# A change to a kernel

A Trainium2 kernel in raw Bass for eight cores. Each change is traced through the code before it is run; then its result is given, and at the end why.

## The inputs

From the reference program:

~~~python
kernel_name = 'mk_sandwich_d1_jaxref_r8_15f12c'
~~~

The reference program's inputs, by name, type and shape, before any split over the cores:

~~~text
L0_attn_x: float32 [4, 1024, 128]
L0_attn_Wqkv_w: float32 [384, 128]
L0_attn_Wqkv_b: float32 [384]
L0_attn_gn_w: float32 [128]
L0_attn_gn_b: float32 [128]
L0_attn_out_w: float32 [128, 128]
L0_attn_out_b: float32 [128]
L0_ffn_Wqkv: float32 [6, 128, 3072]
L0_ffn_q_scale: float32 [6, 64]
L0_ffn_k_scale: float32 [6, 64]
L0_ffn_Wo: float32 [6, 1024, 128]
L0_ffn_ln_g: float32 [6, 128]
L0_ffn_ln_b: float32 [6, 128]
L0_ffn_W1: float32 [6, 128, 682]
L0_ffn_b1: float32 [6, 682]
L0_ffn_W2: float32 [6, 341, 128]
L0_ffn_b2: float32 [6, 128]
~~~

## The kernel

This version passes the check below. Parts that the changes do not touch are left out, as marked.

~~~python
from contextlib import ExitStack
import numpy as np
import concourse.bass as bass
from concourse import mybir
F32 = mybir.dt.float32
F32R = mybir.dt.float32r
BF16 = mybir.dt.bfloat16
ALU = mybir.AluOpType
ACT = mybir.ActivationFunctionType
AX = mybir.AxisListType
B, S, D = 4, 1024, 128
P = 128
DEPTH = 6
HEADS, DH, WIN = 16, 64, 32
INNER = HEADS * DH
HALF = DH // 2
HID = int(D * 4 * 2 / 3)
HCH = [(c, min(128, HID - c)) for c in range(0, HID, 128)]
CH = len(HCH)
# ... lines 20 to 24 left out
TILES = 5
L = TILES * P
# ... lines 27 to 32 left out
QUADS = 4
QH = HEADS // QUADS
QC = QH * DH
UL = TILES * QUADS
UNITS = DEPTH * UL
WINDOWS = P // WIN
GK = 2 * WIN
VC = 2 * (DH + 1)
WINDOW_SLOTS = (3, 2, 3, 2, 2)
K_LAG, V_LAG, QT_LAG, S_LAG, MAX_LAG, EXP_LAG, PT_LAG, O_LAG, NORM_LAG, OT_LAG, Y_LAG, YW_LAG = (
    1, 1, 2, 3, 4, 4, 5, 5, 6, 6, 7, 8)
RAW_RING, V_RING, ROT_RING, NORM_RING, Q_RING, SCORE_RING, PROB_RING, PT_RING, O_RING = 3, 4, 3, 2, 2, 2, 2, 2, 2
STORE_TURNS = 2
CHUNKS = [range(0, 2), range(2, 4), range(4, 5)]
NCH = len(CHUNKS)
FT = max(len(c) for c in CHUNKS) * P
FTT = FT // P
def chunk_slot(f):
    l, c = divmod(f, NCH)
    return l * UL + (CHUNKS[c][-1] + 1) * QUADS - 1 + (Y_LAG if f == DEPTH * NCH - 1 else YW_LAG)
CHUNK_AT = {chunk_slot(f): f for f in range(DEPTH * NCH)}
RESULT_SLOTS = {stage: [UNITS + n for n in slots] for stage, slots in (
    ("straighten", (4, 7, 11)), ("transpose", (5, 8, 11)), ("stats", (7, 8, 12)), ("sum", (8, 8, 12)))}
SLOTS = RESULT_SLOTS["sum"][-1] + 1
def chunk_of_tile(t):
    return next(c for c, tiles in enumerate(CHUNKS) if t in tiles)
def kernel_program(nc, x, wkv_t, bkv, wq_t, bq, gn_w, gn_b, wo_t, bo,
                   Wqkv, q_scale, k_scale, Wo, ln_g, ln_b, W1, b1, W2, b2,
                   rotary, band, ident_dram, block_in, seam_in, v_dram, out):
    with ExitStack() as ctx:
        def sb(name, shape, dtype=F32):
            return ctx.enter_context(nc.sbuf_tensor(name, shape, dtype))
        def sem(name):
            return ctx.enter_context(nc.semaphore(name))
        def sems(names):
            return [sem(name) for name in names.split()]
# ... lines 69 to 74 left out
        QK_PS, VP_PS, QT_PS, SO_PS, Y_PS, F_PS = bank[0], bank[1], bank[2], bank[3:5], bank[5][:, 0:P], bank[6:8]
# ... lines 76 to 81 left out
        X = sb("X", [P, WIN + L + 1])
        Y = sb("Y", [P, L + 1])
        resid = sb("resid", [P, ALL_TILES, D])
        ident = sb("ident", [P, P])
# ... lines 86 to 109 left out
        cssq = sb("cssq", [P, 2])
        gstat = sb("gstat", [P, 5])
        wqk = sb("wqk", [P, QUADS, 2, QC])
        wqk_hi = sb("wqk_hi", [P, 2, QUADS, 2, QC], F32R)
# ... lines 114 to 120 stand in the diff
        w2 = sb("w2", [P, 2, CH, D])
        fcols = sb("fcols", [P, 2, 3 + 2 * CH])
        xw = sb("xw", [P, 2, 2, P], F32R)
        band_sb = sb("band_sb", [P, TILES, WINDOWS, GK])
        masks = sb("masks", [P, TILES, WINDOWS, GK], BF16)
        one_hot = sb("one_hot", [P, WIN], BF16)
        square = sb("square", [P, 2 * QH, DH])
        sumsq = sb("sumsq", [P, ROT_RING, 2, 2 * QH])
# ... lines 129 to 138 left out
        rsum = sb("rsum", [P, O_RING, 2, 2])
        pT = sb("pT", [P, PT_RING, 2, P])
        o_sb = sb("o_sb", [P, O_RING, 2, 2, DH])
        oT = sb("oT", [P, O_RING, 2 * P])
        fstat = sb("fstat", [P, FTT, 6])
# ... lines 144 to 149 stand in the diff
        hidden = sb("hidden", [P, CH, FT])
        straight = xnT[:, 0:2 * FT].rearrange("p (a n) -> p a n", a=2)
        result_sb = xn[:, 0:TILES, :]
        ident_in, kv_in, consts_in, memory_set, out_stored = sems(
            "ident_in kv_in consts_in memory_set out_stored")
        ffn_in = sems("ffn_in_even ffn_in_odd")
# ... lines 156 to 162 stand in the diff
        tables_set, w_high, w_split, xw_high, xw_ready = sems(
            "tables_set w_high w_split xw_high xw_ready")
        ln_parts_done, ln_mv_done, ln_var_done, ln_rs_done = sems("ln_parts_done ln_mv_done ln_var_done ln_rs_done")
        (a_xn, a_xnT_ps, a_xnT, a_kv_ps, a_kv, a_state_ps, a_state, a_q_ps, a_q, a_ctx_ps, a_ctx) = sems(
            "a_xn a_xnT_ps a_xnT a_kv_ps a_kv a_state_ps a_state a_q_ps a_q a_ctx_ps a_ctx")
        (a_mean_ps, a_mean, a_sq, a_var_ps, a_var, a_rs, a_scale, a_shift, a_gn) = sems(
            "a_mean_ps a_mean a_sq a_var_ps a_var a_rs a_scale a_shift a_gn")
        a_out_ps, a_out, a_ln2, a_x1, a_xn2, a_xn2T_ps, a_x = sems("a_out_ps a_out a_ln2 a_x1 a_xn2 a_xn2T_ps a_x")
        proj_done, v_done, qkT_done, s_done, pT_done, o_done, oT_done, y_done = sems(
            "proj_done v_done qkT_done s_done pT_done o_done oT_done y_done")
        square_done, v_kept, qk_kept, exp_done, o_kept, pT_kept = sems(
            "square_done v_kept qk_kept exp_done o_kept pT_kept")
        sin_done, rot_done, qcos_done, qsum_done, ssq_done, max_done, shift_done, rsum_done, norm_done, y_written = sems(
# ... lines 176 to 193 stand in the diff
        TABLE_SLOTS = (10, 12, 13, 14, 17)
        def pieces(n, slots):
            return [divmod(i, 2) for i, slot in enumerate(slots) if slot == n % UL]
        def wait(eng, semaphore, count):
            if count > 0:
                eng.wait_ge(semaphore, count)
        def unit(n, lag):
            return n - lag if 0 <= n - lag < UNITS else None
# ... lines 202 to 205 left out
        def chunk(n, lag):
            return CHUNK_AT.get(n - lag)
        def result(n, stage):
            return next((c for c, slot in enumerate(RESULT_SLOTS[stage]) if slot == n), None)
        def f_ps(f):
            return F_PS if f < DEPTH * NCH - 1 else SO_PS
        def chunk_columns(f):
            tiles = CHUNKS[f % NCH]
            return tiles[0] * P, len(tiles)
        LN_CALLS = {"x": 0, ("out", 0): 2, ("x1", 0): 3, ("out", 1): 4, ("x1", 1): 5} | {
# ... lines 216 to 220 left out
        def _(sp):
            def row(v, n):
                return v.rearrange("(a n) -> a n", a=1).broadcast_to([P, n])
            def col(v):
                return v.rearrange("(n a) -> n a", a=1)
# ... lines 226 to 229 left out
            sp.dma_start(ident[:], ident_dram).then_inc(ident_in, 16)
            load_x(1)
            for dst, src in ((wkv_sb[:], wkv_t), (wq_sb[:], wq_t), (bkv_sb[:], row(bkv, 2 * D)), (cols[:, 0:1], col(bq))):
                sp.dma_start(dst, src).then_inc(kv_in, 16)
            for dst, src in (
                (block[:], block_in), (cols[:, 1:2], col(gn_w)), (cols[:, 2:3], col(gn_b)), (wout_sb[:], wo_t),
# ... lines 236 to 278 stand in the diff
                sp.wait_ge(v_kept, u + 1)
                sp.dma_start(v_dram[j, :, WIN + t * P:WIN + (t + 1) * P, :].rearrange("g n c -> n g c"),
                             raw[:, u % RAW_RING].rearrange("p g c d -> p g (c d)")).then_inc(done, 16)
            def lay_values(u):
                t, j = u % UL // QUADS, u % QUADS
                done, _ = laid(u)
                sp.wait_ge(*stored(u))
                wait(sp, o_done, u - V_RING + 1)
                for g in range(2):
                    keys = bass.AP(tensor=v_dram.tensor, offset=(2 * j + g) * (WIN + L) * VC + t * P * VC,
# ... lines 289 to 298 stand in the diff
            sp.wait_ge(zeros_stored, 16)
            for u in range(UNITS):
                store_values(u)
                if u > 0:
# ... lines 303 to 314 stand in the diff
                sp.dma_start(out[tiles[0] * P:(tiles[-1] + 1) * P].rearrange("(n p) d -> p n d", p=P),
                             result_sb[:, tiles[0]:tiles[-1] + 1, :]).then_inc(out_stored, 16)
            sp.wait_ge(out_stored, NCH * 16)
        @blk.vector
        def _(dve):
            def ln_stats(tile, call, halves, arrived=None):
                first = LN_CALLS[call]
# ... lines 322 to 327 left out
                for h, half in enumerate(halves):
                    dve.wait_ge(ln_parts_done, first + h + 1)
# ... lines 330 to 332 left out
                for h, half in enumerate(halves):
                    dve.wait_ge(ln_mv_done, first + h + 1)
                    dve.tensor_scalar(ln_var[:, half[0]:half[-1] + 1], ln_mv[:, half[0]:half[-1] + 1, 1], EPS, None,
                                      ALU.add).then_inc(ln_var_done, 1)
            def ln_scale(dst, tile, call, halves, done):
                for h, half in enumerate(halves):
                    dve.wait_ge(ln_rs_done, LN_CALLS[call] + h + 1)
                    for i in half:
                        last = dve.tensor_scalar(dst(i), tile(i), ln_mv[:, i, 0:1], ln_rs[:, i:i + 1],
                                                 ALU.subtract, ALU.mult)
# ... lines 343 to 355 stand in the diff
            for i in range(ALL_TILES // 2):
                dve.wait_ge(a_kv_ps, i + 1)
# ... lines 358 to 371 stand in the diff
                last = dve.tensor_copy(one_hot[rows], ident[rows, GK * g:GK * g + WIN])
            last.then_inc(masks_set, 1)
            dve.wait_ge(a_mean_ps, 1)
            dve.tensor_scalar(gstat[:, 0:1], bank[7][:, 0:1], -1.0, None, ALU.mult).then_inc(a_mean, 1)
            for t in range(TILES):
                make_table(0, t)
            dve.wait_ge(a_var_ps, 1)
            dve.tensor_scalar(gstat[:, 1:2], bank[7][:, 0:1], EPS, None, ALU.add).then_inc(a_var, 1)
            dve.wait_ge(a_rs, 1)
            dve.tensor_tensor(gstat[:, 3:4], gstat[:, 2:3], cols[:, 1:2], ALU.mult).then_inc(a_scale, 1)
            dve.wait_ge(a_scale, 1)
            dve.scalar_tensor_tensor(out=gstat[:, 4:5], in0=gstat[:, 3:4], scalar=gstat[:, 0:1],
                                     in1=cols[:, 2:3], op0=ALU.mult, op1=ALU.add).then_inc(a_shift, 1)
# ... lines 385 to 404 left out
            def clear_seam():
                column = X[:, WIN + SEAM:WIN + SEAM + 1]
                dve.tensor_tensor(column, column, seam[:], ALU.mult).then_inc(x_seam, 1)
            def window(g, step):
                l, t = divmod(g, TILES)
                side = g % 2
# ... lines 411 to 419 left out
                else:
                    dve.wait_ge(xw_high, g + 1)
                    dve.tensor_tensor(xw[:, side, 1], columns, xw[:, side, 0], ALU.subtract).then_inc(xw_ready, 1)
# ... lines 423 to 426 left out
            def stats(f):
                _, tiles = chunk_columns(f)
                dve.wait_ge(ft_done, f + 1)
                for i in range(tiles):
                    last = dve.bn_stats(fstat[:, i, :], f_ps(f)[0][:, i * P:(i + 1) * P])
                last.then_inc(fstat_done, 1)
                dve.wait_ge(fstat_done, f + 1)
                for i in range(tiles):
                    last = dve.bn_aggr(fmv[:, i, :], fstat[:, i, :])
# ... lines 436 to 448 stand in the diff
                dve.wait_ge(up_done, f * CH + (2 if k < 2 else CH))
                value = f_ps(f)[1][0:cn, k * FT:k * FT + n] if k < 2 else f_ps(f)[0][0:cn, FT:FT + n]
# ... lines 451 to 467 stand in the diff
                dve.wait_ge(z_ps, c + 1)
                ln_stats(result_tile(c), ("final", c), [CHUNKS[c]])
            def result_sum(c):
                ln_scale(tile_of(scaled), result_tile(c), ("final", c), [CHUNKS[c]], z_ln)
# ... lines 472 to 484 stand in the diff
                dve.tensor_reduce(rowmax[:, u % SCORE_RING], score_ps, AX.X, ALU.max).then_inc(max_done, 1)
            def subtract_max(u):
                r = u % SCORE_RING
                wait(dve, exp_done, u - SCORE_RING + 1)
                dve.wait_ge(max_done, u + 1)
                dve.tensor_tensor(scores[:, r].rearrange("p (c g) k -> p g c k", c=2), score_ps,
                                  rowmax[:, r, :, :, None].broadcast_to([P, 2, 2, GK]),
                                  ALU.subtract).then_inc(shift_done, 1)
            def invert_sums(u):
                dve.wait_ge(o_done, u + 1)
                wait(dve, norm_done, u - O_RING + 1)
                dve.reciprocal(rsum[:, u % O_RING], out_ps[:, :, :, DH]).then_inc(rsum_done, 1)
            def normalize_out(u):
                r = u % O_RING
                wait(dve, oT_done, u - O_RING + 1)
# ... lines 500 to 504 left out
            def rotate(u):
# ... lines 506 to 511 left out
                if t == 0:
                    dve.wait_ge(tables_set, (l + 1) * TILES)
                wait(dve, qkT_done, u - ROT_RING + 1)
                dve.tensor_tensor(halves(cos_sin[:, 1]), halves(heads)[:, :, :, ::-1],
                                  halves(tab[:, :, 1, None, :].broadcast_to([P, 2, QH, DH])), ALU.mult).then_inc(sin_done, 1)
                dve.tensor_tensor(cos_sin[:, 0, 1], heads[:, 1],
                                  tab[:, 1, 0, None, :].broadcast_to([P, QH, DH]), ALU.mult).then_inc(rot_done, 1)
                dve.wait_ge(sin_done, u + 1)
                dve.tensor_tensor(heads[:, 0], heads[:, 0],
                                  tab[:, 0, 0, None, :].broadcast_to([P, QH, DH]), ALU.mult).then_inc(qcos_done, 1)
                dve.wait_ge(qcos_done, u + 1)
# ... lines 523 to 532 stand in the diff
                    steps[n](1)
                if (u := unit(n, MAX_LAG)) is not None:
                    find_max(u)
                if (u := unit(n, NORM_LAG)) is not None:
                    invert_sums(u)
                if (u := unit(n, MAX_LAG)) is not None:
# ... lines 539 to 561 stand in the diff
                if (u := unit(n, 0)) is not None:
                    rotate(u)
                if next_window:
                    window(n // QUADS + 1, 1)
                if (u := unit(n, 0)) is not None:
                    sum_squares(u)
# ... lines 568 to 582 stand in the diff
        @blk.gpsimd
        def _(pool):
            def ln_pow(call, halves):
                for h, half in enumerate(halves):
                    here = slice(half[0], half[-1] + 1)
# ... lines 588 to 590 left out
            def split_weights(l, j, s):
                pool.wait_ge(w_high, l * PIECES + j * 2 + s + 1)
                pool.tensor_tensor(wqk_lo[:, l % 2, j, s], wqk[:, j, s], wqk_hi[:, l % 2, j, s],
                                   ALU.subtract).then_inc(w_split, 1)
            pool.memset(half_neg[:], -0.5).then_inc(memory_set, 1)
            pool.memset(X[:, 0:WIN + 1], 0.0).then_inc(memory_set, 1)
            pool.memset(k_sb[:, :, :, 0:WIN], 0.0).then_inc(memory_set, 1)
# ... lines 598 to 612 left out
            for n in range(SLOTS):
                if n < len(calls := ("out", "x1")):
                    ln_pow((calls[n], 1), LOCAL[1:2])
                if (f := chunk(n, 1)) is not None:
                    tiles = chunk_columns(f)[1]
                    pool.wait_ge(eps_done, f + 1)
                    pool.tensor_tensor(frs[:, 0:tiles], fvar[:, 0:tiles], half_neg[:, 0:tiles],
                                       ALU.pow).then_inc(frs_done, 1)
                if (u := unit(n, K_LAG)) is not None:
                    r = u % ROT_RING
# ... lines 623 to 628 stand in the diff
                                       ALU.pow).then_inc(rnorm_done, 1)
                    pool.wait_ge(rnorm_done, u + 1)
                    pool.wait_ge(ksum_done, u + 1)
                    pool.wait_ge(qsum_done, u + 1)
                    pool.tensor_tensor(rot[:, r, 0], rot[:, r, 0],
                                       rnorm[:, u % NORM_RING, :, None].broadcast_to([P, 2 * QH, DH]),
                                       ALU.mult).then_inc(scaled_done, 1)
# ... lines 636 to 638 left out
                if (u := unit(n, YW_LAG)) is not None and u % UL == QUADS - 1:
                    pool.wait_ge(y_written, u // QUADS + 1)
                    column = Y[:, SEAM:SEAM + 1]
                    pool.tensor_tensor(column, column, seam[:], ALU.mult).then_inc(y_seam, 1)
# ... lines 643 to 645 left out
        def _(act):
# ... lines 647 to 652 left out
            for h in range(2):
                act.wait_ge(a_q_ps, h + 1)
                act.activation(qT[:, 512 * h:512 * h + 512], bank[h][:], ACT.Identity,
                               bias=cols[:, 0:1]).then_inc(a_q, 1)
# ... lines 657 to 662 left out
            for h in range(2):
                act.activation(xnT[:, 512 * h:512 * h + 512], ctxT[:, 512 * h:512 * h + 512], ACT.Square,
                               bias=gstat[:, 0:1], accum_out=cssq[:, h:h + 1]).then_inc(a_sq, 1)
            act.wait_ge(a_shift, 1)
            for half in LOCAL:
                here = slice(half[0] * P, (half[-1] + 1) * P)
                act.activation(qT[:, here], ctxT[:, here], ACT.Identity,
                               scale=gstat[:, 3:4], bias=gstat[:, 4:5]).then_inc(a_gn, 1)
            def keep_input(h):
                half, w = LOCAL[h], len(LOCAL[h]) * P
                act.wait_ge(a_xn2T_ps, h + 1)
                for side in range(2):
                    rows = slice(64 * side, 64 * side + 64)
                    c = WIN + half[0] * P + side
# ... lines 677 to 682 stand in the diff
                act.wait_ge(fback_done, f + 1)
                act.activation(fxn[:, 0:w], f_ps(f)[1][:, 0:w], ACT.Identity, scale=fcols[:, l % 2, 0:1],
                               bias=fcols[:, l % 2, 1:2]).then_inc(fscale_done, 1)
            def gelu(f, k):
                l, (c0, cn), w = f // NCH, HCH[k], chunk_columns(f)[1] * P
                act.wait_ge(up_done, f * CH + (1 if k < 2 else CH))
                src = f_ps(f)[0][0:cn, k * FT:k * FT + w] if k < 2 else f_ps(f)[0][0:cn, 0:w]
                act.activation(gate[0:cn, k, 0:w], src, ACT.Gelu,
                               bias=fcols[0:cn, l % 2, 3 + CH + k:4 + CH + k]).then_inc(gelu_done, 1)
            def keep_v(u):
# ... lines 693 to 695 left out
                act.activation(raw[:, u % RAW_RING, :, :, 0:DH].rearrange("p g c d -> p c g d"),
                               VP_PS[:, 0:QC].rearrange("p (c g d) -> p c g d", c=2, g=2), ACT.Copy).then_inc(v_kept, 1)
            def keep_oT(u):
                act.wait_ge(oT_done, u + 1)
                act.activation(oT[:, u % O_RING, :], OT_PS, ACT.Copy).then_inc(o_kept, 1)
            def keep_pT(u):
                act.wait_ge(pT_done, u + 1)
                act.activation(pT[:, u % PT_RING].rearrange("p c n -> p (c n)"), PT_PS, ACT.Copy).then_inc(pT_kept, 1)
            def keep_qk(u):
# ... lines 705 to 708 left out
                act.activation(k_sb[:, j, :, WIN + t * P:WIN + (t + 1) * P], qkT[:, 2:4], ACT.Copy).then_inc(qk_kept, 1)
            def take_squares(u):
                act.wait_ge(proj_done, u + 1)
                wait(act, ssq_done, u)
                act.activation(square[:].rearrange("p h d -> p (h d)"), QK_PS, ACT.Square).then_inc(square_done, 1)
            def exponentials(u):
# ... lines 715 to 720 stand in the diff
                act.wait_ge(x_ready, (DEPTH - 1) * NCH + c + 1)
                wait(act, z_ps, c - 1)
                for side in range(2):
                    rows = slice(64 * side, 64 * side + 64)
                    last = act.activation(straight[rows, c % 2, 0:w],
                                          X[rows, WIN + c0 + side:WIN + c0 + side + w], ACT.Copy)
                last.then_inc(z_straight, 1)
# ... lines 728 to 754 stand in the diff
        def _(pe):
            def transposes(src, h, half, dst, ready, done):
                pe.wait_ge(ready, h + 1)
# ... lines 758 to 765 left out
            pe.wait_ge(kv_in, NKV * 16)
# ... lines 767 to 808 left out
            def to_tokens(f):
                c, tiles = chunk_columns(f)
# ... lines 811 to 826 left out
            def up(f, step):
# ... lines 828 to 830 left out
                if step < 2:
                    if step == 0:
                        pe.wait_ge(fscale_done, f + 1)
                    side_ps, first = ((f_ps(f)[0], HID), (f_ps(f)[1], 0))[step]
                    for k in range(2):
                        c0, cn = HCH[k]
# ... lines 837 to 839 left out
                pe.wait_ge(gelu_done, f * CH + 2)
                c0, cn = HCH[2]
                part(f_ps(f)[0][:, 0:n], HID + c0, cn)
                part(f_ps(f)[0][:, FT:FT + n], c0, cn).then_inc(up_done, 1)
            def down(f):
# ... lines 845 to 852 stand in the diff
                if j == 0:
                    pe.wait_ge(xw_ready, u // QUADS + 1)
                if t == 0:
                    pe.wait_ge(w_split, l * PIECES + (j + 1) * 2)
                wait(pe, qsum_done, u)
                split_product(QK_PS, u // QUADS, l, j).then_inc(proj_done, 1)
            def project_v(u, n):
                l, t, j = parts(u)
                wait(pe, pT_kept, through(n, PT_LAG))
                wait(pe, v_kept, u)
                if t == 0 and j == 0:
                    pe.wait_ge(wv_in[l % 2], (l // 2 + 1) * 16)
# ... lines 865 to 885 left out
            def score(u):
# ... lines 887 to 889 left out
                for c in range(2):
                    for w in range(WINDOWS):
                        for g in range(2):
                            rows = slice(GK * g, GK * (g + 1))
# ... lines 894 to 896 left out
                    for w in range(WINDOWS):
                        for g in range(2):
                            rows = slice(GK * g, GK * (g + 1))
# ... lines 900 to 903 left out
            def attend(u):
                pe.wait_ge(pT_kept, u + 1)
                pe.wait_ge(*laid(u))
                for c in range(2):
                    for w in range(WINDOWS):
                        for g in range(2):
                            rows = slice(GK * g, GK * (g + 1))
# ... lines 911 to 915 left out
            def transpose_out(u, n):
                pe.wait_ge(norm_done, u + 1)
                wait(pe, qk_kept, through(n, QT_LAG))
                wait(pe, o_kept, u)
                for c in range(2):
                    last = pe.transpose(OT_PS[:, c * P:(c + 1) * P],
                                        o_sb[:, u % O_RING, c].rearrange("p g d -> p (g d)"), ident[:])
                last.then_inc(oT_done, 1)
            def add_to_y(u):
# ... lines 925 to 936 stand in the diff
                if (u := unit(n, 0)) is not None:
                    project(u)
                if (f := chunk(n, 3)) is not None:
# ... lines 940 to 977 left out
def rotary_tables(half):
# ... lines 979 to 984 left out
    scale = base[None, :] ** power[:, None]
    tab = np.zeros((L, 2, 2, DH), np.float64)
    for side, s in enumerate((scale * 8.0, 1.0 / scale)):
# ... lines 988 to 991 left out
def band_masks(half):
# ... lines 993 to 998 left out
    rows = np.zeros((2, GK, TILES, WINDOWS, GK), np.float32)
    rows[:, 0:WIN] = np.where(seen, np.float32(0), np.float32(MASKED)).reshape(WIN, TILES, WINDOWS, GK)
    return rows.reshape(P, TILES, WINDOWS, GK)
def kernel(**inputs):
# ... lines 1003 to 1007 left out
    same = (group[:, None] == group[None, :]).astype(np.float32)
    shared = {
        "wkv_t": np.ascontiguousarray(w[D:].T), "bkv": a["L0_attn_Wqkv_b"][D:],
        "wq_t": np.ascontiguousarray(w[:D].T), "bq": a["L0_attn_Wqkv_b"][:D],
        "gn_w": a["L0_attn_gn_w"], "gn_b": a["L0_attn_gn_b"],
        "wo_t": np.ascontiguousarray(a["L0_attn_out_w"].T), "bo": a["L0_attn_out_b"],
    }
    shared |= {k: a["L0_ffn_" + k] for k in
               ("Wqkv", "q_scale", "k_scale", "Wo", "ln_g", "ln_b", "W1", "b1", "W2", "b2")}
    shared |= {
        "ident_dram": np.eye(P, dtype=np.float32),
        "block_in": np.ascontiguousarray(np.stack([same, same / np.float32(A_HEAD * S)], axis=1)),
    }
    x = a["L0_attn_x"]
    maps = []
# ... lines 1023 to 1037 left out
~~~

## The check

Each version is built for the chip and then run in the instruction-level simulator with its race detector on. The run must end, and the outputs must be finite and agree with the reference within bounds. A version can fail by a data race, a semaphore race, a deadlock, NaN or inf, wrong values, a read of memory that it has not written, or a refusal by the build. The simulator fills memory that was never written with NaN and refuses most reads of bytes that still belong to an earlier tile. The race detector takes semaphore waits and drains, with what follows from them, as order. Queue order serves between TensorE's matmuls and transposes, except in the row-tile case below; on another engine it does not order a compute instruction's write after an earlier compute instruction's read, whatever the distance. It also counts as data races, when nothing orders them, two engines on one PSUM bank and 32-partition quadrant, reads included; two matmuls from different row tiles of one tiling mode into one bank and quadrant; and two Pool instructions in which different Q7 cores both read or both write the same 16 partitions, the cores being counted from each operand's start partition. A wait on an engine's compute instruction covers its earlier compute instructions. Most reads of SBUF or PSUM bytes last written under another tensor's name are refused, padding included.

## Change 1, to the kernel above

~~~diff
--- before.py
+++ after.py
@@ -114,7 +114,7 @@
         wqk_lo = sb("wqk_lo", [P, 2, QUADS, 2, QC], F32R)
         wv = sb("wv", [P, 2, QUADS, QC])
         wo = sb("wo", [P, 2, INNER // P, D])
-        scales = sb("scales", [P, 2, 2, 2, DH])
+        scales = sb("scales", [P, 2, 2, DH])
         tables = sb("tables", [P, 2, TILES, 2, 2, DH])
         rotary_sb = sb("rotary_sb", [P, TILES, 2, 2, DH])
         w1 = sb("w1", [P, 2, 2 * HID])
@@ -144,6 +144,7 @@
         fmv = sb("fmv", [P, FTT, 2])
         fvar = sb("fvar", [P, FTT])
         frs = sb("frs", [P, FTT])
+        fshift = sb("fshift", [P, FTT])
         fnorm = sb("fnorm", [P, FTT, P])
         fxn = sb("fxn", [P, FT])
         gate = sb("gate", [P, CH, FT])
@@ -156,7 +157,8 @@
         x_in = sems("x_in_first x_in_second")
         wqk_in = [sem(f"wqk_in_quad{j}") for j in range(QUADS)]
         wv_in = sems("wv_in_even wv_in_odd")
-        attn_in = sems("attn_in_even attn_in_odd")
+        wo_in = sems("wo_in_even wo_in_odd")
+        scales_in = sems("scales_in_even scales_in_odd")
         zeros_stored, masks_set = sems("zeros_stored masks_set")
         v_stored = [sem(f"v_stored_turn{i}") for i in range(STORE_TURNS)]
         v_laid = [sem(f"v_laid_slot{i}") for i in range(V_RING)]
@@ -176,18 +178,18 @@
             "sin_done rot_done qcos_done qsum_done ssq_done max_done shift_done rsum_done norm_done y_written")
         floor_done, rnorm_done, ksum_done, scaled_done = sems("floor_done rnorm_done ksum_done scaled_done")
         y_seam, x_seam, x_ready = sems("y_seam x_seam x_ready")
-        ft_done, fstat_done, faggr_done, eps_done, frs_done, fnorm_done, fback_done, fscale_done = sems(
-            "ft_done fstat_done faggr_done eps_done frs_done fnorm_done fback_done fscale_done")
+        ft_done, fstat_done, faggr_done, eps_done, frs_done, fshift_done, fnorm_done, fback_done, fscale_done = sems(
+            "ft_done fstat_done faggr_done eps_done frs_done fshift_done fnorm_done fback_done fscale_done")
         up_done, gelu_done, hid_done, down_done = sems("up_done gelu_done hid_done down_done")
         z_straight, z_ps, z_ln, z_out = sems("z_straight z_ps z_ln z_out")
         def stored(u):
             return v_stored[u % STORE_TURNS], (u // STORE_TURNS + 1) * 16
         def laid(u):
             return v_laid[u % V_RING], (u // V_RING + 1) * 2 * 16
-        NKV, NCONST, NATTN, NFFN = 4, 8, 7, 6 + 2 * CH
+        NKV, NCONST, NSCALE, NFFN = 4, 8, 2, 8
         NSET = 5
         WARM_UP = 10
-        ATTENTION_AT, FEED_FORWARD_AT, QUADS_AT = 6, 15, 17
+        WV_AT, SCALES_AT, WO_AT, QUADS_AT, FEED_FORWARD_AT = 3, (5, 6), 9, (8, 11, 16, 19), (12, 13, 14, 15, 16, 17, 18, 19)
         PIECES = QUADS * 2
         ROUND_SLOTS = (2, 5, 6, 9, 12, 13, 14, 17)
         SPLIT_SLOTS = (6, 6, 6, 10, 14, 15, 18, 18)
@@ -236,43 +238,41 @@
                 (bo_sb[:], row(bo, D)), (rotary_sb[:], rotary), (band_sb[:], band), (seam[:], seam_in),
             ):
                 sp.dma_start(dst, src).then_inc(consts_in, 16)
-            def load_quads(l):
-                for j in range(QUADS):
-                    if l > 0:
-                        sp.wait_ge(w_split, (l - 1) * PIECES + (j + 1) * 2)
-                    sp.dma_start(wqk[:, j], Wqkv[l].rearrange(
-                        "p (s j n) -> p j s n", s=3, j=QUADS)[:, j, 0:2]).then_inc(wqk_in[j], 16)
+            def load_quad(l, j):
+                if l > 0:
+                    sp.wait_ge(w_split, (l - 1) * PIECES + (j + 1) * 2)
+                sp.dma_start(wqk[:, j], Wqkv[l].rearrange(
+                    "p (s j n) -> p j s n", s=3, j=QUADS)[:, j, 0:2]).then_inc(wqk_in[j], 16)
+            def load_wv(l):
                 wait(sp, v_done, (l - 1) * UL)
                 sp.dma_start(wv[:, l % 2], Wqkv[l].rearrange(
                     "p (s j n) -> p s j n", s=3, j=QUADS)[:, 2]).then_inc(wv_in[l % 2], 16)
-            def load_attention(l):
+            def load_scales(l, side):
+                wait(sp, tables_set, (l - 1) * TILES)
+                sp.dma_start(scales[:, l % 2, side, :],
+                             row((q_scale, k_scale)[side][l], DH)).then_inc(scales_in[l % 2], 16)
+            def load_wo(l):
                 wait(sp, y_done, (l - 1) * TILES)
-                wait(sp, tables_set, (l - 1) * TILES)
-                for dst, src in (
-                    (wo[:, l % 2], Wo[l].rearrange("(c p) n -> p c n", p=P)),
-                    (scales[:, l % 2, 0, 0, :], row(q_scale[l], DH)),
-                    (scales[:, l % 2, 1, 0, :], row(k_scale[l], DH)),
-                    (scales[:, l % 2, 0, 1, 0:HALF], row(q_scale[l, HALF:DH], HALF)),
-                    (scales[:, l % 2, 0, 1, HALF:DH], row(q_scale[l, 0:HALF], HALF)),
-                    (scales[:, l % 2, 1, 1, 0:HALF], row(k_scale[l, HALF:DH], HALF)),
-                    (scales[:, l % 2, 1, 1, HALF:DH], row(k_scale[l, 0:HALF], HALF)),
-                ):
-                    sp.dma_start(dst, src).then_inc(attn_in[l % 2], 16)
-            def load_feed_forward(l):
+                sp.dma_start(wo[:, l % 2], Wo[l].rearrange("(c p) n -> p c n", p=P)).then_inc(wo_in[l % 2], 16)
+            def load_feed_forward(l, n):
                 wait(sp, x_ready, (l - 1) * NCH)
-                for dst, src in (
-                    (w1[:, l % 2], W1[l]),
-                    (w2[:, l % 2, 0:CH - 1, :], W2[l, 0:(CH - 1) * P, :].rearrange("(c p) n -> p c n", p=P)),
-                    (w2[0:HCH[-1][1], l % 2, CH - 1, :], W2[l, (CH - 1) * P:HID, :]),
-                    (fcols[:, l % 2, 0:1], col(ln_g[l])), (fcols[:, l % 2, 1:2], col(ln_b[l])),
-                    (fcols[:, l % 2, 2:3], col(b2[l])),
-                ):
-                    sp.dma_start(dst, src).then_inc(ffn_in[l % 2], 16)
-                for side in range(2):
-                    for c, (c0, cn) in enumerate(HCH):
-                        k = 3 + side * CH + c
-                        sp.dma_start(fcols[0:cn, l % 2, k:k + 1],
-                                     col(b1[l, side * HID + c0:side * HID + c0 + cn])).then_inc(ffn_in[l % 2], 16)
+                if n == 0:
+                    dst, src = w1[:, l % 2], W1[l]
+                elif n == 1:
+                    dst, src = (w2[:, l % 2, 0:CH - 1, :],
+                                W2[l, 0:(CH - 1) * P, :].rearrange("(c p) n -> p c n", p=P))
+                elif n == 2:
+                    dst, src = w2[0:HCH[-1][1], l % 2, CH - 1, :], W2[l, (CH - 1) * P:HID, :]
+                elif n < 6:
+                    dst, src = fcols[:, l % 2, n - 3:n - 2], col((ln_g, ln_b, b2)[n - 3][l])
+                elif n == 6:
+                    dst = fcols[:, l % 2, 3:3 + 2 * CH].rearrange("p (s c) -> p s c", s=2)[:, :, 0:CH - 1]
+                    src = bass.AP(tensor=b1.tensor, offset=l * 2 * HID, ap=[[1, P], [HID, 2], [P, CH - 1]])
+                else:
+                    c0, cn = HCH[-1]
+                    dst = fcols[0:cn, l % 2, 3:3 + 2 * CH].rearrange("p (s c) -> p s c", s=2)[:, :, CH - 1]
+                    src = bass.AP(tensor=b1.tensor, offset=l * 2 * HID + c0, ap=[[1, cn], [HID, 2]])
+                sp.dma_start(dst, src).then_inc(ffn_in[l % 2], 16)
             def store_values(u):
                 t, j = u % UL // QUADS, u % QUADS
                 done, _ = stored(u)
@@ -289,10 +289,16 @@
                                    ap=[[VC, GK], [WIN * VC, WINDOWS], [1, VC]])
                     sp.dma_start(vs[GK * g:GK * (g + 1), u % V_RING].rearrange("p w c d -> p w (c d)"),
                                  keys).then_inc(done, 16)
-            load_quads(0)
-            load_attention(0)
-            load_feed_forward(0)
-            load_quads(1)
+            for j in range(QUADS):
+                load_quad(0, j)
+            for side in range(2):
+                load_scales(0, side)
+            load_wv(0)
+            load_wo(0)
+            for j in range(QUADS):
+                load_quad(1, j)
+            for n in range(NFFN):
+                load_feed_forward(0, n)
             sp.wait_ge(memory_set, NSET)
             sp.dma_start(v_dram[:, :, 0:WIN, :].rearrange("j g n c -> n (j g) c"),
                          zeros[:, None, :].broadcast_to([WIN, 2 * QUADS, VC])).then_inc(zeros_stored, 16)
@@ -303,12 +309,16 @@
                     lay_values(u - 1)
                 l, m = u // UL + 1, u % UL
                 if l < DEPTH:
-                    if m == ATTENTION_AT:
-                        load_attention(l)
-                    if m == FEED_FORWARD_AT:
-                        load_feed_forward(l)
-                    if m == QUADS_AT and l + 1 < DEPTH:
-                        load_quads(l + 1)
+                    if m == WV_AT:
+                        load_wv(l)
+                    if m in SCALES_AT:
+                        load_scales(l, SCALES_AT.index(m))
+                    if m == WO_AT:
+                        load_wo(l)
+                    if m in FEED_FORWARD_AT:
+                        load_feed_forward(l, FEED_FORWARD_AT.index(m))
+                    if m in QUADS_AT and l + 1 < DEPTH:
+                        load_quad(l + 1, QUADS_AT.index(m))
             lay_values(UNITS - 1)
             for c, tiles in enumerate(CHUNKS):
                 sp.wait_ge(z_out, c + 1)
@@ -343,13 +353,15 @@
                     last.then_inc(done, 1)
             def tile_of(buffer):
                 return lambda i: buffer[:, i, :]
-            def round_weights(l, j, s):
-                dve.wait_ge(wqk_in[j], (l + 1) * 16)
-                wait(dve, proj_done, (l - 1) * UL)
-                dve.tensor_copy(wqk_hi[:, l % 2, j, s], wqk[:, j, s]).then_inc(w_high, 1)
+            def round_weights(j, s):
+                dve.wait_ge(wqk_in[j], 16)
+                dve.tensor_copy(wqk_hi[:, 0, j, s], wqk[:, j, s]).then_inc(w_high, 1)
             def make_table(l, t):
-                dve.wait_ge(attn_in[l % 2], (l // 2 + 1) * NATTN * 16)
-                dve.tensor_tensor(tables[:, l % 2, t], rotary_sb[:, t], scales[:, l % 2], ALU.mult).then_inc(tables_set, 1)
+                dve.wait_ge(scales_in[l % 2], (l // 2 + 1) * NSCALE * 16)
+                dve.tensor_tensor(tables[:, l % 2, t, :, 0, :], rotary_sb[:, t, :, 0, :], scales[:, l % 2], ALU.mult)
+                dve.tensor_tensor(tables[:, l % 2, t, :, 1, :].rearrange("p s (a d) -> p s a d", a=2),
+                                  rotary_sb[:, t, :, 1, :].rearrange("p s (a d) -> p s a d", a=2),
+                                  scales[:, l % 2].rearrange("p s (a d) -> p s a d", a=2)[:, :, ::-1], ALU.mult).then_inc(tables_set, 1)
             ln_stats(tile_of(resid), "x", WHOLE, x_in)
             ln_scale(tile_of(xn), tile_of(resid), "x", WHOLE, a_xn)
             dve.wait_ge(kv_in, NKV * 16)
@@ -358,14 +370,14 @@
                 dve.tensor_tensor(kv[:, 2 * i:2 * i + 2, :], bank[2 + i][:].rearrange("p (t n) -> p t n", t=2),
                                   bkv_sb[:, None, :].broadcast_to([P, 2, 2 * D]), ALU.add).then_inc(a_kv, 1)
             for s in range(2):
-                round_weights(0, 0, s)
+                round_weights(0, s)
             dve.wait_ge(consts_in, NCONST * 16)
             dve.wait_ge(ident_in, 16)
             dve.wait_ge(a_state_ps, 1)
             dve.tensor_tensor(state[:], bank[6][:, 0:P], block[:, 0, :], ALU.mult).then_inc(a_state, 1)
             for j in range(1, QUADS):
                 for s in range(2):
-                    round_weights(0, j, s)
+                    round_weights(j, s)
             dve.tensor_copy(masks[:], band_sb[:])
             for g in range(2):
                 rows = slice(GK * g, GK * (g + 1))
@@ -436,13 +448,11 @@
                 last.then_inc(faggr_done, 1)
                 dve.wait_ge(faggr_done, f + 1)
                 dve.tensor_scalar(fvar[:, 0:tiles], fmv[:, 0:tiles, 1], EPS, None, ALU.add).then_inc(eps_done, 1)
-            def normalize(f):
+            def shift_of(f):
                 _, tiles = chunk_columns(f)
                 dve.wait_ge(frs_done, f + 1)
-                for i in range(tiles):
-                    last = dve.tensor_scalar(fnorm[:, i, :], f_ps(f)[0][:, i * P:(i + 1) * P],
-                                             fmv[:, i, 0:1], frs[:, i:i + 1], ALU.subtract, ALU.mult)
-                last.then_inc(fnorm_done, 1)
+                dve.scalar_tensor_tensor(out=fshift[:, 0:tiles], in0=fmv[:, 0:tiles, 0], scalar=-1.0, in1=frs[:, 0:tiles],
+                                         op0=ALU.mult, op1=ALU.mult).then_inc(fshift_done, 1)
             def gated(f, k):
                 l, (c0, cn), n = f // NCH, HCH[k], chunk_columns(f)[1] * P
                 dve.wait_ge(gelu_done, f * CH + k + 1)
@@ -451,17 +461,6 @@
                 dve.scalar_tensor_tensor(out=hidden[0:cn, k, 0:n], in0=value,
                                          scalar=fcols[0:cn, l % 2, 3 + k:4 + k], in1=gate[0:cn, k, 0:n],
                                          op0=ALU.add, op1=ALU.mult).then_inc(hid_done, 1)
-            def residual(f):
-                l, (c, tiles) = f // NCH, chunk_columns(f)
-                n = tiles * P
-                dve.wait_ge(down_done, f + 1)
-                for side in range(2):
-                    rows = slice(64 * side, 64 * side + 64)
-                    last = dve.scalar_tensor_tensor(
-                        out=X[rows, WIN + c + side:WIN + c + side + n], in0=f_ps(f)[1][rows, 0:n],
-                        scalar=fcols[rows, l % 2, 2:3], in1=Y[rows, c + side:c + side + n],
-                        op0=ALU.add, op1=ALU.add)
-                last.then_inc(x_ready, 1)
             def result_tile(c):
                 return lambda i: END_PS[c][:, (i - CHUNKS[c][0]) * D:(i - CHUNKS[c][0] + 1) * D]
             def result_stats(c):
@@ -472,13 +471,6 @@
                 here = slice(CHUNKS[c][0], CHUNKS[c][-1] + 1)
                 dve.wait_ge(z_ln, c + 1)
                 dve.tensor_tensor(result_sb[:, here, :], scaled[:, here, :], resid[:, here, :], ALU.add).then_inc(z_out, 1)
-            def write_y(u):
-                g = u // QUADS
-                c = g % TILES * P
-                dve.wait_ge(y_done, g + 1)
-                dve.tensor_tensor(Y[0:64, c:c + P], Y_PS[0:64, 0:P], X[0:64, WIN + c:WIN + c + P], ALU.add)
-                dve.tensor_tensor(Y[64:128, c + 1:c + 1 + P], Y_PS[64:128, 0:P],
-                                  X[64:128, WIN + c + 1:WIN + c + 1 + P], ALU.add).then_inc(y_written, 1)
             def find_max(u):
                 dve.wait_ge(s_done, u + 1)
                 wait(dve, o_done, through(u + S_LAG, O_LAG))
@@ -523,10 +515,8 @@
                 dve.tensor_tensor(cos_sin[:, 0, 0], heads[:, 0], cos_sin[:, 1, 0], ALU.add).then_inc(qsum_done, 1)
             def sum_squares(u):
                 dve.wait_ge(square_done, u + 1)
+                wait(dve, floor_done, u - ROT_RING + 1)
                 dve.tensor_reduce(sumsq[:, u % ROT_RING, 0, :], square[:], AX.X, ALU.add).then_inc(ssq_done, 1)
-                dve.wait_ge(ssq_done, u + 1)
-                dve.tensor_scalar(sumsq[:, u % ROT_RING, 1, :], sumsq[:, u % ROT_RING, 0, :], 1e-24, None,
-                                  ALU.max).then_inc(floor_done, 1)
             for n in range(SLOTS):
                 l_now, _, j_now = parts(n)
                 if n < len(steps := (out_stats, out_residual, layers_input)):
@@ -539,23 +529,17 @@
                     subtract_max(u)
                 if (u := unit(n, NORM_LAG)) is not None:
                     normalize_out(u)
-                if (u := unit(n, YW_LAG)) is not None and u % QUADS == QUADS - 1 and u < UNITS - 1:
-                    write_y(u)
                 if (f := chunk(n, 1)) is not None:
                     stats(f)
                 if result(n, "stats") == 0:
                     result_stats(0)
-                if (f := chunk(n, 4)) is not None:
-                    residual(f)
-                    if f % NCH == 0 and f // NCH < DEPTH - 1:
-                        dve.wait_ge(x_ready, f + 1)
-                        clear_seam()
+                if (f := chunk(n, 4)) is not None and f % NCH == 0 and f // NCH < DEPTH - 1:
+                    dve.wait_ge(x_ready, f + 1)
+                    clear_seam()
                 next_window = n < UNITS - QUADS and j_now == (
                     WINDOW_SLOTS[(n // QUADS + 1) % TILES] if n >= QUADS else QUADS - 1)
                 if (f := chunk(n, 3)) is not None:
                     gated(f, 0)
-                    if unit(n, Y_LAG) == UNITS - 1:
-                        write_y(UNITS - 1)
                     gated(f, 1)
                 if next_window:
                     window(n // QUADS + 1, 0)
@@ -568,15 +552,13 @@
                 if n == RESULT_SLOTS["sum"][0]:
                     result_sum(0)
                 if (f := chunk(n, 1)) is not None:
-                    normalize(f)
+                    shift_of(f)
                 if (f := chunk(n, 3)) is not None:
                     gated(f, 2)
                 if n < UNITS:
                     if l_now + 1 < DEPTH:
                         if n % UL in TABLE_SLOTS:
                             make_table(l_now + 1, TABLE_SLOTS.index(n % UL))
-                        for j, s in pieces(n, ROUND_SLOTS):
-                            round_weights(l_now + 1, j, s)
                 if (c := result(n, "stats")) is not None and c > 0:
                     result_stats(c)
                     result_sum(c)
@@ -623,6 +605,8 @@
                     k_cos, k_sin = (rot[:, r, part, QH:2 * QH, :] for part in range(2))
                     pool.wait_ge(rot_done, u + 1)
                     pool.tensor_tensor(k_cos, k_cos, k_sin, ALU.add).then_inc(ksum_done, 1)
+                    pool.wait_ge(ssq_done, u + 1)
+                    pool.tensor_scalar(sumsq[:, r, 1, :], sumsq[:, r, 0, :], 1e-24, None, ALU.max).then_inc(floor_done, 1)
                     pool.wait_ge(floor_done, u + 1)
                     wait(pool, scaled_done, u - NORM_RING + 1)
                     pool.tensor_tensor(rnorm[:, u % NORM_RING, :], sumsq[:, r, 1, :], half_neg[:, 0:2 * QH],
@@ -677,6 +661,12 @@
                     last = act.activation(X[rows, c:c + w], F_PS[h][rows, 0:w], ACT.Copy)
                 last.then_inc(a_x, 1)
             keep_input(0)
+            def normalize(f):
+                act.wait_ge(fshift_done, f + 1)
+                for i in range(chunk_columns(f)[1]):
+                    last = act.activation(fnorm[:, i, :], f_ps(f)[0][:, i * P:(i + 1) * P], ACT.Identity,
+                                          scale=frs[:, i:i + 1], bias=fshift[:, i:i + 1])
+                last.then_inc(fnorm_done, 1)
             def scale_normal(f):
                 l, w = f // NCH, chunk_columns(f)[1] * P
                 act.wait_ge(ffn_in[l % 2], (l // 2 + 1) * NFFN * 16)
@@ -715,6 +705,25 @@
                 act.wait_ge(shift_done, u + 1)
                 wait(act, pT_done, u - PROB_RING + 1)
                 act.activation(probs[:, u % PROB_RING], scores[:, u % SCORE_RING], ACT.Exp).then_inc(exp_done, 1)
+            def write_y(u):
+                g = u // QUADS
+                c = g % TILES * P
+                act.wait_ge(y_done, g + 1)
+                act.activation(Y[0:64, c:c + P], Y_PS[0:64], ACT.Copy)
+                act.activation(Y[64:128, c + 1:c + 1 + P], Y_PS[64:128], ACT.Copy).then_inc(y_written, 1)
+            def residual(f):
+                l, (c, tiles) = f // NCH, chunk_columns(f)
+                n = tiles * P
+                act.wait_ge(down_done, f + 1)
+                for side in range(2):
+                    rows = slice(64 * side, 64 * side + 64)
+                    last = act.activation(X[rows, WIN + c + side:WIN + c + side + n], f_ps(f)[1][rows, 0:n],
+                                          ACT.Identity, bias=fcols[rows, l % 2, 2:3])
+                last.then_inc(x_ready, 1)
+            def round_weights(l, j, s):
+                act.wait_ge(wqk_in[j], (l + 1) * 16)
+                wait(act, proj_done, (l - 1) * UL)
+                act.activation(wqk_hi[:, l % 2, j, s], wqk[:, j, s], ACT.Copy).then_inc(w_high, 1)
             def straighten(c):
                 c0, tiles = chunk_columns(c)
                 w = tiles * P
@@ -728,27 +737,37 @@
             for n in range(SLOTS):
                 if n == 3:
                     keep_input(1)
+                if (u := unit(n, 0)) is not None:
+                    take_squares(u)
+                if (u := unit(n, OT_LAG)) is not None and n - 1 >= 0 and False:
+                    keep_oT(u)
+                if (f := chunk(n, 2)) is not None:
+                    scale_normal(f)
+                if (f := chunk(n, 4)) is not None:
+                    gelu(f, 2)
+                    if (u := unit(n - 1, EXP_LAG)) is not None:
+                        exponentials(u)
+                    residual(f)
                 if (f := chunk(n, 3)) is not None:
                     gelu(f, 0)
                     gelu(f, 1)
-                if (u := unit(n, 0)) is not None:
-                    take_squares(u)
-                if n < UNITS and (f := chunk(n, 2)) is not None:
-                    scale_normal(f)
                 if (u := unit(n, PT_LAG)) is not None:
                     keep_pT(u)
-                if n >= UNITS and (f := chunk(n, 2)) is not None:
-                    scale_normal(f)
                 if (u := unit(n, QT_LAG)) is not None:
                     keep_qk(u)
-                if (f := chunk(n, 3)) is not None:
-                    gelu(f, 2)
-                if (u := unit(n, EXP_LAG)) is not None:
+                if chunk(n, 3) is None and (u := unit(n, EXP_LAG)) is not None:
                     exponentials(u)
                 if (u := unit(n, V_LAG)) is not None:
                     keep_v(u)
                 if (u := unit(n, OT_LAG)) is not None:
                     keep_oT(u)
+                if (u := unit(n, YW_LAG)) is not None and u % QUADS == QUADS - 1 and u < UNITS - 1:
+                    write_y(u)
+                if (f := chunk(n, 1)) is not None:
+                    normalize(f)
+                if n < UNITS - UL:
+                    for j, s in pieces(n, ROUND_SLOTS):
+                        round_weights(n // UL + 1, j, s)
                 if (c := result(n, "straighten")) is not None:
                     straighten(c)
         @blk.tensor
@@ -845,8 +864,13 @@
                 l, n = f // NCH, chunk_columns(f)[1] * P
                 pe.wait_ge(hid_done, (f + 1) * CH)
                 for k, (c0, cn) in enumerate(HCH):
-                    last = pe.matmul(f_ps(f)[1][:, 0:n], w2[0:cn, l % 2, k, :], hidden[0:cn, k, 0:n],
-                                     start=(k == 0), stop=(k == CH - 1))
+                    pe.matmul(f_ps(f)[1][:, 0:n], w2[0:cn, l % 2, k, :], hidden[0:cn, k, 0:n],
+                              start=(k == 0), stop=False)
+                c = chunk_columns(f)[0]
+                for side in range(2):
+                    rows = slice(64 * side, 64 * side + 64)
+                    last = pe.matmul(f_ps(f)[1][rows, 0:n], ident[:, rows], Y[:, c + side:c + side + n],
+                                     start=False, stop=True)
                 last.then_inc(down_done, 1)
             def project(u):
                 l, t, j = parts(u)
@@ -925,12 +949,15 @@
                 l, t, j = parts(u)
                 pe.wait_ge(o_kept, u + 1)
                 if j == 0:
-                    pe.wait_ge(attn_in[l % 2], (l // 2 + 1) * NATTN * 16)
+                    pe.wait_ge(wo_in[l % 2], (l // 2 + 1) * 16)
                     wait(pe, y_written, u // QUADS)
                 for c in range(2):
-                    last = pe.matmul(Y_PS, wo[:, l % 2, 2 * j + c, :], oT[:, u % O_RING, c * P:c * P + P],
-                                     start=(j == 0 and c == 0), stop=(j == QUADS - 1 and c == 1))
+                    pe.matmul(Y_PS, wo[:, l % 2, 2 * j + c, :], oT[:, u % O_RING, c * P:c * P + P],
+                              start=(j == 0 and c == 0), stop=False)
                 if j == QUADS - 1:
+                    for side in range(2):
+                        rows, first = slice(64 * side, 64 * side + 64), WIN + t * P + side
+                        last = pe.matmul(Y_PS[rows], ident[:, rows], X[:, first:first + P], start=False, stop=True)
                     last.then_inc(y_done, 1)
             pe.wait_ge(masks_set, 1)
             for n in range(SLOTS):
~~~

### Trace

1. The hunks in order.
- `scales` shrinks to [P,2,2,DH]; `fshift` [P,FTT] is new. `attn_in` splits into `wo_in` and `scales_in`; `fshift_done` is added. Net space does not grow.
- SP loads are cut into pieces: NSCALE=2, NFFN=8, with new slots.
- `round_weights` for layers 1 and up moves to ACT. `make_table` becomes two multiplies with swapped halves.
- `normalize`, `residual` and `write_y` move to ACT. DVE keeps `shift_of`, and the floor of `sumsq` goes to Pool.
- The ACT loop is reordered, with `exponentials` deferred around chunk slots.
- PE `down` adds Y through `ident`; `add_to_y` adds X through `ident`.

2. SP loads. `ffn_in` gets eight DMAs, n=0..7, and `scale_normal` waits for `(l//2+1)*NFFN*16`, so 128 per use. FEED_FORWARD_AT has eight slots. The fcols pieces cover 3+s*CH+c for c=0..CH-2, then c=CH-1. For l=1, `load_feed_forward(1, 0)` at m=12 waits `x_ready` 0. For l=2 at u=32 it waits 3, met by `residual(2)` at slot 31. That wait orders the overwrite.

3. Quads. `load_quad(2,0)` at m=8 of layer 0 waits `w_split` 8+2. SPLIT_SLOTS puts the first pieces at slot 6, and m=11, 16, 19 follow slots 10, 15, 18. Initial `load_quad(1,j)` waits 2..8, supplied by Pool's `split_weights` behind the DVE rounding before the loop, whose inputs were issued earlier. No cycle appears in the printed lines. ACT rounding waits `proj_done` (l-1)*20, also reached long before.

4. Tables. `scales_in` rises by 32 per layer, and the wait is `(l//2+1)*2*16`. The cos half uses scale as stored; the sin half uses `[:, :, ::-1]`, which reproduces the old swapped copy. `tables_set` sits on the second multiply and so covers the first on DVE.

5. Sum-of-squares floor. Pool waits `ssq_done`, floors, increments `floor_done`, and waits for it before the power. DVE waits `floor_done` u-2 before reusing a ring of 3: for u=3 it waits 1. That wait closes the reuse.

6. Normalize. The old form is (x-mean)*frs; the new one is frs*x + (-mean*frs), the same formula. `fshift_done` orders fshift. `shift_of` waited `frs_done`, so frs is also complete by the time ACT sees that semaphore. ACT may read PSUM and take per-partition SBUF scale and bias.

7. Chunk slots: layer 0 has 15, 23, 27; the final chunk has 119+7=126. Does deferred `gelu(f,2)` form a cycle? For f=0, DVE slot 18 `gated(0,2)` needs gelu_done 3 from ACT slot 19, behind `take_squares(19)`. That needs proj_done 20, hence qsum_done 19, and ssq_done 19; both come from DVE slot 18 before `gated(0,2)`. `exponentials(14)` follows at slot 19, while `subtract_max(15)` only needs exp_done 14. The printed waits do not close a loop here. PE's placement of `up` step 2 is left out.

8. `add_to_y`. The old DVE sum touched `X[0:64, WIN+c...]` and `X[64:128, WIN+c+1...]` separately. The new moving operand is `X[:, first:first+P]`, all 128 partitions. The output `Y_PS[rows]` with `ident[:, rows]` has K=128 and M=64, so there are column tiles and no differing row tiles. The bank bits were set by the j=0, c=0 start matmul, so these add. Algebra selects only the wanted 64 rows, but the other 64 are multiplied by zero. The engine still reads them, and zero times NaN is NaN.

9. Are those extra bytes written? Take side 1, t=4: first = WIN+513, range up to WIN+640 = WIN+L, the last column of X. `keep_input` writes rows `64*side` at `c = WIN + half[0]*P + side`, so rows 0..63 end at WIN+L-1 and only rows 64..127 reach WIN+L. The printed memset covers `X[:, 0:WIN+1]`. `residual` has the same offsets. X[0:64, WIN+L] has no writer in any printed line. Unit 19 reads it at slot 26.

10. `down` has the same shape: `Y[:, c+side:c+side+n]`. For f=0, side 1, the range is columns 1..256, all rows. `write_y` for tiles 0 and 1 fills rows 0..63 only to column 255. Column 256 belongs to tile 2, unit 11, written on ACT at slot 19. In that slot `residual(f)` stands first and waits `down_done` 1. So Y[0:64,256] cannot have been written by `write_y` when `down(0)` reads it. Any clear of Y lies in left-out lines; the passing readers needed at most column 0 of rows 64..127 cleared. With no wider clear, the zeros of `ident[:, 64:128]` meet unwritten bytes when `down(0)` reads Y[0:64,256].

11. `write_y` coverage. DVE lost both calls, the ordinary one and the special `write_y(UNITS - 1)`. The ACT loop has only `u % QUADS == QUADS - 1 and u < UNITS - 1`. Its last call is u=115, so `y_written` stops at 29. Nothing writes Y tile 4 of layer 5. `to_tokens(17)` at slot 126 needs that tile. Its wait is in left-out lines, but Y came from DVE and was read by PE, so a wait on count 30 is expected there. That would stall PE for ever; without it the values are stale. This is a second fault, met at slot 126.

12. Later overwrites: does `write_y` for tile 2 race `down(0)`'s read of column 256? ACT has waited `down_done` first, so the order holds. The line `and n - 1 >= 0 and False` is dead, so `keep_oT` runs once per unit.

13. Weighing. The missing last `write_y` is certain and fatal, but it bites at slot 126 of 133. The unwritten bytes enter matmuls near slots 18 to 26, through Y column 256 and then X column WIN+L; the simulator fills them with NaN. The forecast is NaN in PSUM first, with the hang on `y_written` as the alternative should unseen memsets cover both columns, and a refused unwritten read as another naming of the same fault.

Verdict before the run: it produces NaN or inf (chance of passing: 3 in 100).

### Result

The version was refused by the build.

~~~text
ValueError: Your last dimension for in_b1 ap.ap=[[1, 128], [341, 2], [128, 2]] isn't contiguous! This results in O(n) DMAs for 1 element each. Fix or silence with `dma_start(..., allow_slow_non_contiguous=True)` or `with nc.allow_non_contiguous_dma(reason=...)`, which add [1, 1] padding
  line 1061, in kernel: kernel_program(nc, out=out, v_dram=v_dram, **args)
  line 222, in kernel_program: @blk.sync
  line 301, in _: load_feed_forward(0, n)
  line 275, in load_feed_forward: sp.dma_start(dst, src).then_inc(ffn_in[l % 2], 16)
~~~

## Trying a fix

The message refuses the source of `load_feed_forward` at `n == 6`. With `HID` 341 and `CH` 3, its access pattern is [[1, 128], [341, 2], [128, 2]]: the last dimension steps 128 elements. The change set this off by packing several bias columns into one DMA. Piece 7 makes the same slip, ending in [341, 2]. The old `col(b1[...])` form ended in a dimension of one element. A repair can supply contiguous last dimensions without silencing the check, so pieces 6 and 7 become one side each, with `CH` column DMAs. The eight slots stay, while `NFFN` must count 6 + 2*3 = 12 completions.

Steps 9 to 11 found faults hidden behind this refusal. They are mended too: Pool clears `X[0:64, WIN+L]` and `Y[0:64]` at columns 256, 512 and 640, and ACT gets the missing `write_y(UNITS - 1)`.

~~~diff
--- before.py
+++ after.py
@@ -187,5 +187,5 @@
         def laid(u):
             return v_laid[u % V_RING], (u // V_RING + 1) * 2 * 16
-        NKV, NCONST, NSCALE, NFFN = 4, 8, 2, 8
+        NKV, NCONST, NSCALE, NFFN = 4, 8, 2, 6 + 2 * CH
         NSET = 5
         WARM_UP = 10
@@ -266,11 +266,11 @@
                 elif n < 6:
                     dst, src = fcols[:, l % 2, n - 3:n - 2], col((ln_g, ln_b, b2)[n - 3][l])
-                elif n == 6:
-                    dst = fcols[:, l % 2, 3:3 + 2 * CH].rearrange("p (s c) -> p s c", s=2)[:, :, 0:CH - 1]
-                    src = bass.AP(tensor=b1.tensor, offset=l * 2 * HID, ap=[[1, P], [HID, 2], [P, CH - 1]])
                 else:
-                    c0, cn = HCH[-1]
-                    dst = fcols[0:cn, l % 2, 3:3 + 2 * CH].rearrange("p (s c) -> p s c", s=2)[:, :, CH - 1]
-                    src = bass.AP(tensor=b1.tensor, offset=l * 2 * HID + c0, ap=[[1, cn], [HID, 2]])
+                    side = n - 6
+                    for c, (c0, cn) in enumerate(HCH):
+                        k = 3 + side * CH + c
+                        sp.dma_start(fcols[0:cn, l % 2, k:k + 1],
+                                     col(b1[l, side * HID + c0:side * HID + c0 + cn])).then_inc(ffn_in[l % 2], 16)
+                    return
                 sp.dma_start(dst, src).then_inc(ffn_in[l % 2], 16)
             def store_values(u):
@@ -298,5 +298,5 @@
             for j in range(QUADS):
                 load_quad(1, j)
-            for n in range(NFFN):
+            for n in range(len(FEED_FORWARD_AT)):
                 load_feed_forward(0, n)
             sp.wait_ge(memory_set, NSET)
@@ -575,4 +575,8 @@
                 pool.tensor_tensor(wqk_lo[:, l % 2, j, s], wqk[:, j, s], wqk_hi[:, l % 2, j, s],
                                    ALU.subtract).then_inc(w_split, 1)
+            pool.memset(X[0:64, WIN + L:WIN + L + 1], 0.0)
+            for tiles in CHUNKS:
+                edge = (tiles[-1] + 1) * P
+                pool.memset(Y[0:64, edge:edge + 1], 0.0)
             pool.memset(half_neg[:], -0.5).then_inc(memory_set, 1)
             pool.memset(X[:, 0:WIN + 1], 0.0).then_inc(memory_set, 1)
@@ -752,4 +756,6 @@
                     gelu(f, 0)
                     gelu(f, 1)
+                    if unit(n, Y_LAG) == UNITS - 1:
+                        write_y(UNITS - 1)
                 if (u := unit(n, PT_LAG)) is not None:
                     keep_pT(u)
~~~

The column DMAs are those of the passing kernel, and six single pieces plus two of three give the 12 that `scale_normal` waits for. The new memsets raise no count: later Pool increments reach PE and ACT through `scaled_done`, which likely orders them. `write_y(UNITS - 1)` stands at slot 126 as it did on DVE. The main risk is the left-out PE order: ACT now carries `write_y` and `residual` behind other copies, which could close a loop or leave a race. Chance of passing: 50 in 100.

The patched version deadlocked.

~~~text
DeadlockException: Deadlock detected!
simulate(): machine quiescent with 16 timeline(s) still parked — deadlock:
  Core 0: PE waits for ACT, ACT waits for PE.
  Core 0: PE is stuck at I-9127 (Matmult, kernel.py:961): y_written (Sem186) is 0 and must be >= 1. ACT I-6208 (Activation, kernel.py:717) would add 1, but comes 4 instructions after I-6202, where ACT is stuck; 29 more instructions would add to it.
  Core 0: ACT is stuck at I-6202 (EventSemaphore, just before kernel.py:690): v_done (Sem164) is 10 and must be >= 11. PE I-9131 (Matmult, kernel.py:895) would add 1, but comes 3 instructions after I-9127, where PE is stuck; 109 more instructions would add to it.
[cut]
~~~

### A second try, on top of the first

The refusal is gone; a deadlock that it hid shows in slot 11, before any chunk. PE is stuck in `add_to_y(4)`, at slot 4 + `Y_LAG` = 11, whose `wait(pe, y_written, u // QUADS)` wants 1. That count comes from `write_y(3)`, due at 3 + `YW_LAG` = 11, four instructions behind the point where ACT waits. ACT waits in `keep_v(10)` for `v_done` 11, which PE gives three instructions after its own stop. On DVE `write_y` stood early and behind no copy; the move put it after `keep_v` and `keep_oT`. A repair must issue it before `keep_v`. ACT had already passed every earlier wait of the slot, so directly before `keep_v` suffices. `residual` moves along just ahead of it, keeping `down`'s read of column 256 before tile 2's write.

~~~diff
--- before.py
+++ after.py
@@ -752,5 +752,4 @@
                     if (u := unit(n - 1, EXP_LAG)) is not None:
                         exponentials(u)
-                    residual(f)
                 if (f := chunk(n, 3)) is not None:
                     gelu(f, 0)
@@ -764,10 +763,12 @@
                 if chunk(n, 3) is None and (u := unit(n, EXP_LAG)) is not None:
                     exponentials(u)
+                if (f := chunk(n, 4)) is not None:
+                    residual(f)
+                if (u := unit(n, YW_LAG)) is not None and u % QUADS == QUADS - 1 and u < UNITS - 1:
+                    write_y(u)
                 if (u := unit(n, V_LAG)) is not None:
                     keep_v(u)
                 if (u := unit(n, OT_LAG)) is not None:
                     keep_oT(u)
-                if (u := unit(n, YW_LAG)) is not None and u % QUADS == QUADS - 1 and u < UNITS - 1:
-                    write_y(u)
                 if (f := chunk(n, 1)) is not None:
                     normalize(f)
~~~

`write_y(3)` needs only `y_done` 1, given by PE in slot 10, so `add_to_y(4)` and then `keep_v(10)` go on; later tiles repeat the pattern. `residual` waits for `down_done`, whose place in the PE loop is left out: if `down` stands behind `add_to_y` in slot 19, the two engines lock again. The reads of the cleared columns of X and Y through `ident` also still face the race detector for the first time. Chance of passing: 52 in 100.

The patched version passed the check.

The run confirms that the patched version passes; it was not run on a chip. The patch cures both faults. It gives up merging the b1 loads, and `residual` follows more copies. No run tested the memsets, `write_y(UNITS - 1)` or the `residual` move alone; the memsets and that move rest on guesses at left-out lines. "A repair must issue it before `keep_v`" is too strong: reordering PE is another way, but it was not tried. Moving `project_v` ahead of `add_to_y` would free `keep_v` only; `write_y(3)` also stood behind `keep_oT(5)`, so `transpose_out(5)` would have to come before `add_to_y(4)` too, and its place is left out.

## Why change 1 failed

The builder's rule is in its message: in this raw Bass kernel, a DMA whose last dimension is not contiguous is refused unless explicitly allowed. The Trainium skill's page "DMA: Bandwidth & Descriptors" says why it matters: a strided last dim lowers to one descriptor per element. Before the change, `col(...)` took one contiguous run of `b1` per DMA, which the builder accepts.

The second fault is one of order. Each engine issues in program order, so an increment placed behind a wait never comes if the engine that should satisfy the wait needs that increment first. While `write_y` was on DVE, the wait in `keep_v` did not stand ahead of it.

On a chip. The build refuses this version, so no program exists and nothing reaches a chip.

The trace in hindsight. Step 2 fell short. It covered the b1 pieces with "3+s*CH+c for c=0..CH-2, then c=CH-1", checking destination columns and the count, and never wrote out the source pattern, whose last pair could be read from the printed line before the run.

The trace also missed the deadlock. Step 11 looked at which units ACT's `write_y` serves, not at its place behind `keep_v`. The `y_written` wait in `add_to_y` and the `v_done` wait that the message puts in `keep_v` had to be followed together. PE's order of `add_to_y` and `project_v` is left out, so reading could make this loop likely, not certain.

Step 13 ranked NaN first on the strength of steps 9 and 10, which rest on memsets that are not printed. The patched version clears those columns, and no run went without the clears as far as the reads, so whether they gave NaN is not shown. With the b1 loads alone mended, the forecast would still have missed the first failure: the deadlock stands in slot 11, and step 13 puts the unwritten bytes near slots 18 to 26.

Step 11 found a genuine omission: no call of `write_y(UNITS - 1)` remained, and `y_written` would stop at 29. The patched version restores the call on ACT. The consequence of the omission was not run either, since the build stopped first.

To carry over. When a change merges several DMA loads into one hand-built access pattern, put numbers into the source and destination patterns and check that the last dimension has step 1, unless the slow form is allowed on purpose. When work moves to another engine, list the waits that now stand ahead of it and ask whether the engine that satisfies each one first needs the moved work.
